# A change to a kernel

A Trainium2 kernel in raw Bass. Each change is traced through the code before it is run; then its result is given, and at the end why.

## The inputs

From the reference program:

~~~python
kernel_name = 'mk_gnn_resnorm_d2_gnn_r8_b1e5bc'
~~~

The reference program's inputs, by name, type and shape:

~~~text
x: float32 [6250, 128]
src: int32 [106250]
dst: int32 [106250]
edge_attr_64: float32 [106250, 64]
edge_weight: float32 [106250]
L0_gnn_w1: float32 [128, 128]
L0_gnn_w2: float32 [128, 128]
L0_gnn_a: float32 [1, 128]
L1_gnn_We1: float32 [64, 128]
L1_gnn_be1: float32 [128]
L1_gnn_We2: float32 [128, 128]
L1_gnn_be2: float32 [128]
L1_gnn_Wt: float32 [1, 128]
L1_gnn_bt: float32 [128]
L1_gnn_Wn1: float32 [256, 128]
L1_gnn_bn1: float32 [128]
L1_gnn_Wn2: float32 [128, 128]
L1_gnn_bn2: float32 [128]
~~~

## The kernel

This version passes the check below. Parts that the changes do not touch are left out, as marked.

~~~python
from contextlib import ExitStack
import concourse.bass as bass
from concourse import mybir
ALU = mybir.AluOpType
ACT = mybir.ActivationFunctionType
F32 = mybir.dt.float32
BF16 = mybir.dt.bfloat16
I32 = mybir.dt.int32
P = 128
C = 128
NODES = 6250
EDGES = 106250
HEADS = 8
HC = C // HEADS
DC = HEADS + 1
EC = 64
NB = -(-NODES // P)
NCH = 7
NC = NB // NCH
QE = 512
NQ = -(-EDGES // QE)
QP = NQ // 2
TAIL = EDGES - (NQ - 1) * QE
GQ, GT = 3, 12
NG = -(-NQ // GQ)
RG = 4
LASTQ = NQ - (NG - 1) * GQ
W = 64
NP = 6400
HALO = 2
BT = GT + 2 * HALO
LT_TILES = (NG - 1) * GT + BT
NO_NODE = 30000
BIG = float(2 ** 100)
EPS = 1e-5
RB = 4
assert NCH * NC == NB and 2 * QP == NQ and NQ % RB == 0
def is_int(v):
    return isinstance(v, int)
def need(eng, sem, value):
    if is_int(value) and value <= 0:
        return
    eng.wait_ge(sem, value)
def build(nc, x, src, dst, attr, ew, w1, w2, a, We1, be1, We2, be2, Wt, bt, Wn1, bn1, Wn2, bn2,
          hi_d, y_d, rel_d, scan_d, out):
    with ExitStack() as ctx:
        def sb(name, shape, dt=F32):
            return ctx.enter_context(nc.sbuf_tensor(name, shape, dt))
        def sem(name):
            return ctx.enter_context(nc.semaphore(name))
        T = sb("T", [P, 2 * NB, 3, C], BF16)
        acc = sb("acc", [P, 2, NP])
        L = sb("L", [P, RG, BT * HEADS])
        G = sb("G", [P, RG, GT * C])
        Dbc = sb("Dbc", [P, RG, GT * P], BF16)
        ohT = sb("ohT", [P, GQ, QE], BF16)
        oh = sb("oh", [P, GT * W])
        msg = sb("msg", [P, GT * C])
        V = sb("V", [P, GQ, QE])
        E = sb("E", [P, GQ, QE])
        Dsc = sb("Dsc", [BT, RG, P + 1])
        X16 = sb("X16", [BT, P])
        link = sb("link", [P, P + 1])
# ... lines 64 to 67 left out
        XM = sb("XM", [P, P])
        EXT = sb("EXT", [P, P])
        EXs = sb("EXs", [P, GT, DC])
        R64 = sb("R64", [P, NQ * 4])
        IDX = sb("IDX", [P, NQ * 4], I32)
        idx = sb("idx", [P, RG, GT], I32)
        baseR = sb("baseR", [1, NQ], I32)
        tabR = sb("tabR", [1, NQ], I32)
# ... lines 76 to 88 left out
        wN2 = sb("wN2", [P, C])
        bn1B = sb("bn1B", [P, C])
        bn2R = sb("bn2R", [1, C])
        st = sb("st", [P, NCH, 6])
        mv = sb("mv", [P, 2, NCH, 2])
        ve = sb("ve", [P, 2, NCH])
        sd = sb("sd", [P, 2, NCH])
        rs = sb("rs", [P, 2, NCH])
        nm = sb("nm", [P, 2, NCH])
        rd = sb("rd", [P, NCH, HEADS])
        TF = T[:, :, :, :].rearrange("p b k c -> p (b k c)").bitcast(F32)
        xN = TF[:, 0:NB * C].rearrange("p (b c) -> p b c", b=NB)
        xT = acc[:, 0, :]
        oh2 = acc[:, 1, 0:2 * QE]
        hjr = acc[:, 1, 2 * QE:2 * QE + 4 * 2 * C].rearrange("p (r b c) -> p r b c", r=4, b=2)
        D4i = G[0:QP, 0, 0:2 * QE].bitcast(I32).rearrange("p (k e) -> p k e", k=2)
        S4i = G[0:QP, 1, 0:2 * QE].bitcast(I32).rearrange("p (k e) -> p k e", k=2)
        D4 = G[0:QP, 2, 0:2 * QE].rearrange("p (k e) -> p k e", k=2)
        S4 = msg[0:QP, 0:2 * QE].rearrange("p (k e) -> p k e", k=2)
        DR = V[0:QP, 0:2, :]
        DS = oh2[0:QP, 0:2 * QE].rearrange("p (k e) -> p k e", k=2)
        P4i = E[0:QP, 0:2, :].bitcast(I32)
        D128 = Dbc[0:QP, 0, 0:2 * QE].rearrange("p (k e) -> p k e", k=2)
        B64i = sb("B64i", [QP, 2], I32)
        B64 = sb("B64", [QP, 2])
        front = oh[0:HALO, 0:P]
        back = oh[0:16, P:2 * P]
        hiS = G[:, 3, 0:8 * C].rearrange("p (r b c) -> p r b c", r=4, b=2)
        X1 = TF[:, 0:NB * C].rearrange("p (b c) -> p b c", b=NB)
        T2 = TF[:, NB * C:3 * NB * C]
        CW = NCH * C
        def chunk_buffers(at):
            return [T2[:, (at + i) * CW:(at + i + 1) * CW].rearrange("p (b c) -> p b c", b=NCH) for i in range(2)]
        xc = chunk_buffers(0)
        xs = chunk_buffers(2)
        yS = chunk_buffers(4)
        x1T = T2[:, 6 * CW:7 * CW]
        T3 = T2[:, 7 * CW:2 * NB * C]
        Yb = T3[:, 0:RB * QE].rearrange("p (r c) -> p r c", r=RB)
        ewB = T3[:, RB * QE:2 * RB * QE].rearrange("p (r c) -> p r c", r=RB)
        atB = T3[:, 2 * RB * QE:2 * RB * QE + RB * 4 * EC].rearrange("p (r c) -> p r c", r=RB)
        atS = msg[0:EC, 0:QE]
        r1S = msg[:, QE:2 * QE]
        twS = G[:, 0, 0:QE]
        efS = G[:, 0, QE:2 * QE]
        zS = G[:, 1, 0:QE]
        hS = G[:, 1, QE:2 * QE]
        ohB = G[:, 2, 0:4 * W]
        accH = acc[:, 0, :]
        accD = acc[0:DC, 1, :]
        ps = [ctx.enter_context(nc.psum_tensor(f"ps{i}", [P, 512], F32)) for i in range(8)]
        s_w = sem("weights_loaded")
        s_col = sem("columns_loaded")
        s_x = sem("x_loaded")
        s_fill = sem("fills_done")
        s_e = sem("edge_lists_loaded")
        s_row = sem("base_row_loaded")
        s_own = sem("vector_steps")
        s_tab = sem("block_columns_made")
        s_c = sem("constants_made")
        s_c2 = sem("constants_step")
        s_p = sem("prologue_vector_steps")
        s_xt = sem("x_transposed")
        s_xtc = sem("x_transposed_copied")
        s_hh = sem("projections_ready")
        s_hic = sem("hi_copied")
        s_h1 = sem("hj_first_parts")
        s_hr = sem("hj_remainders")
        s_h2 = sem("hj_second_parts")
        s_h3 = sem("hj_third_parts")
        s_odd = sem("odd_blocks_copied")
        s_hw = [sem(f"hi_written_{i}") for i in range(4)]
        s_et = sem("edge_lists_transposed")
        s_etc = sem("edge_lists_copied")
        s_sw = sem("scan_lists_written")
        s_zero = sem("accumulators_cleared")
        s_idx = sem("indices_staged")
        s_g = [sem(f"rows_gathered_{i}") for i in range(RG)]
        s_db = [sem(f"block_destinations_loaded_{i}") for i in range(RG)]
        s_ds = [sem(f"scan_destinations_loaded_{i}") for i in range(RG)]
        s_ohT = sem("block_onehots_ready")
        s_u = sem("sums_ready")
        s_v = sem("scaled_sums_ready")
        s_lk = sem("leaky_ready")
        s_log = sem("logits_ready")
        s_lc = sem("logits_copied")
        s_lt = sem("logits_transposed")
        s_lx = sem("links_spread")
        s_mask = sem("links_ready")
        s_r1 = sem("first_scan_done")
        s_sh1 = sem("carry_down_ready")
        s_r2 = sem("second_scan_done")
        s_r3 = sem("third_scan_done")
        s_sh2 = sem("carry_up_ready")
        s_r4 = sem("fourth_scan_done")
        s_xm = sem("max_subtracted")
        s_exp = sem("exponentials_ready")
        s_ext = sem("exponentials_transposed")
        s_exs = sem("exponentials_copied")
        s_oh = sem("window_onehots_ready")
        s_msg = sem("messages_ready")
        s_agg = sem("aggregates_ready")
        s_acc = sem("aggregates_added")
        s_m = {n: sem("mid_" + n) for n in ("gT", "dmax", "rd", "gat", "xs", "st", "mv", "ve", "sd", "rs", "nm",
                                            "x1", "xT", "xTc", "y", "ys", "cl")}
        s_mx = [sem(f"mid_x_loaded_{i}") for i in range(2)]
        s_yw = [sem(f"y_written_{i}") for i in range(2)]
        s_gy = [sem(f"y_gathered_{i}") for i in range(RB)]
        s_at = [sem(f"attributes_loaded_{i}") for i in range(RB)]
        s_ew = [sem(f"edge_weights_loaded_{i}") for i in range(RB)]
        s_b = {n: sem("edge_" + n) for n in ("at", "atc", "h1", "r1", "ef", "tw", "efs", "z", "zs", "h", "oh",
                                             "agg", "acc", "idx", "cl")}
        s_f = {n: sem("last_" + n) for n in ("o", "xs", "st", "mv", "ve", "sd", "rs", "nm", "x1")}
        s_out = [sem(f"output_written_{i}") for i in range(2)]
        s_passed = {n: sem("waits_passed_" + n) for n in ("sp", "pool", "pe")}
        ctx.enter_context(nc.allow_non_contiguous_dma(reason="a few hundred words in all"))
        block = ctx.enter_context(nc.Block())
        def pair_of(pair, part, blocks):
            flat = T[:, :, :, :].rearrange("p b k c -> p b (k c)")
            if is_int(pair):
                return flat[:, 4 * pair:4 * pair + 2 * blocks:2, part * C:(part + 1) * C]
            return flat[:, bass.ds(4 * pair, blocks, 2), part * C:(part + 1) * C]
        def passed(eng, name):
            eng.sem_inc(s_passed[name], 1)
        def quads(g):
            return LASTQ if is_int(g) and g == NG - 1 else GQ
        def run_steps(eng, step):
            for g in range(RG):
                step(g, g % RG, g // RG)
            turns = (NG - 1 - RG) // RG - 1
            with eng.Fori(0, turns) as k:
                for i in range(RG):
                    step(RG * k + RG + i, i, k + 1)
            for g in range(RG + RG * turns, NG + 2):
                step(g, g % RG, g // RG)
        def stage(g, lag):
            if is_int(g):
                return g - lag if 0 <= g - lag < NG else None
            return g - lag
        def later(q, lag):
            if is_int(q):
                return q - lag if 0 <= q - lag < NQ else None
            return q - lag
        def slot(r, k, lag):
            d = r - lag
            return d % RB, k + d // RB
        def run_edges(eng, edge):
            for q in range(2 * RB):
                edge(q, q % RB, q // RB)
            with eng.Fori(2, NQ // RB - 1) as k:
                for r in range(RB):
                    edge(k * RB + r, r, k)
            for q in range(NQ - RB, NQ + 4):
                edge(q, q % RB, q // RB)
        @block.sync
        def _(sp):
            sp.dma_start(W12[:, 0:C], w1).then_inc(s_w, 16)
            sp.dma_start(W12[:, C:2 * C], w2).then_inc(s_w, 16)
            FB = NB - 1
# ... lines 248 to 286 left out
            with sp.Fori(0, NB // 8) as k:
                for r in range(4):
                    sp.wait_ge(s_hic, 4 * k + r + 1)
                    sp.dma_start(hi_d[bass.ds((k * 8 + r * 2) * P, 2 * P), :].rearrange("(b p) c -> p b c", p=P),
                                 hiS[:, r, :, :]).then_inc(s_hw[r], 16)
            sp.wait_ge(s_hic, NB // 2 + 1)
# ... lines 293 to 297 left out
            def step(g, s, n):
                f = stage(g, 0)
                if f is not None:
                    need(sp, s_ohT, GQ * (f - RG + 1))
                    cnt = quads(f) * QE
                    sp.dma_start(Dbc[:, s, 0:cnt],
                                 rel_d[bass.ds(f * (GQ * QE), cnt)].rearrange("(o e) -> o e", o=1)
                                 .to_broadcast([P, cnt])).then_inc(s_db[s], 16)
                    need(sp, s_lx, f - RG + 1)
                    passed(sp, "sp")
                    sp.dma_start(Dsc[:, s, :], bass.AP(scan_d.tensor, f * (GT * P), [[P, BT], [1, P + 1]])
                                 ).then_inc(s_ds[s], 16)
            run_steps(sp, step)
            sp.wait_ge(s_acc, 2 * NQ)
            def load_x(c):
                if c >= NC:
                    return
                need(sp, s_m["xs"], c - 1)
                b1 = min((c + 1) * NCH, FB)
                if b1 < (c + 1) * NCH:
                    sp.dma_start(xc[c % 2][0:NODES - FB * P, NCH - 1, :], x[FB * P:NODES, :]).then_inc(s_mx[c % 2], 16)
                sp.dma_start(xc[c % 2][:, 0:b1 - c * NCH, :],
                             x[c * CW:b1 * P, :].rearrange("(b p) c -> p b c", p=P)).then_inc(s_mx[c % 2], 16)
            load_x(0)
            load_x(1)
            for c in range(NC):
                sp.wait_ge(s_m["ys"], c + 1)
                sp.dma_start(y_d[c * CW:(c + 1) * CW, :].rearrange("(b p) c -> p b c", p=P),
                             yS[c % 2]).then_inc(s_yw[c % 2], 16)
                load_x(c + 2)
            def load(q, r, last=False):
                need(sp, s_b["at"], q - RB + 1)
                need(sp, s_b["tw"], q - RB + 1)
                if not last:
                    sp.dma_start(atB[:, r, :].rearrange("p (t c) -> p t c", c=EC),
                                 attr[bass.ds(q * QE, QE), :].rearrange("(t p) c -> p t c", p=P)).then_inc(s_at[r], 16)
                    sp.dma_start(ewB[:, r, :], ew[bass.ds(q * QE, QE)].rearrange("(o e) -> o e", o=1)
                                 .to_broadcast([P, QE])).then_inc(s_ew[r], 16)
                    return
                full = TAIL // P
                e0 = q * QE
                sp.wait_ge(s_b["cl"], 1)
                sp.dma_start(atB[:, r, 0:full * EC].rearrange("p (t c) -> p t c", c=EC),
                             attr[e0:e0 + full * P, :].rearrange("(t p) c -> p t c", p=P)).then_inc(s_at[r], 16)
                sp.dma_start(atB[0:TAIL - full * P, r, full * EC:(full + 1) * EC],
                             attr[e0 + full * P:EDGES, :]).then_inc(s_at[r], 16)
                sp.dma_start(ewB[:, r, 0:TAIL], ew[e0:EDGES].rearrange("(o e) -> o e", o=1)
                             .to_broadcast([P, TAIL])).then_inc(s_ew[r], 16)
            for q in range(RB):
                load(q, q)
            with sp.Fori(0, NQ // RB - 2) as k:
                for r in range(RB):
                    load(k * RB + RB + r, r)
            for q in range(NQ - RB, NQ):
                load(q, q % RB, q == NQ - 1)
            for c in range(NC):
                sp.wait_ge(s_f["x1"], c + 1)
                b1 = min((c + 1) * NCH, FB)
                sp.dma_start(out[c * CW:b1 * P, :].rearrange("(b p) c -> p b c", p=P),
                             yS[c % 2][:, 0:b1 - c * NCH, :]).then_inc(s_out[c % 2], 16)
            last = yS[(NC - 1) % 2]
            sp.dma_start(out[FB * P:NODES, :], last[0:NODES - FB * P, NCH - 1, :]).then_inc(s_out[(NC - 1) % 2], 16)
            sp.wait_ge(s_out[0], 16 * ((NC + 1) // 2 + NC % 2))
            sp.wait_ge(s_out[1], 16 * (NC // 2 + 1 - NC % 2))
        @block.gpsimd
        def _(pool):
            pool.memset(ident[:, :], 0.0).then_inc(s_c2, 1)
            pool.memset(down[:, :], 0.0).then_inc(s_c2, 1)
            pool.memset(up[:, :], 0.0).then_inc(s_c2, 1)
            pool.memset(Aw[:, :], 1.0).then_inc(s_c2, 1)
            pool.memset(X16[:, :], 1.0).then_inc(s_c2, 1)
            pool.iota(iotaI[:, :], [[1, W]], base=0, channel_multiplier=0).then_inc(s_c2, 1)
            pool.iota(pI[:, :], [[1, 1]], base=0, channel_multiplier=1).then_inc(s_c2, 1)
            pool.wait_ge(s_c2, 7)
            for m, off in ((ident, 0), (down, HEADS), (up, -HEADS)):
                pool.affine_select(out=m[:, :], in_=m[:, :], compare_op=ALU.not_equal, fill=1.0, base=off,
                                   pattern=[[-1, P]], channel_multiplier=1).then_inc(s_c, 1)
            pool.affine_select(out=Aw[:, :], in_=Aw[:, :], compare_op=ALU.is_ge, fill=0.0, base=0,
                               pattern=[[-HC, HEADS]], channel_multiplier=1).then_inc(s_c2, 1)
            pool.affine_select(out=X16[:, :], in_=X16[:, :], compare_op=ALU.is_ge, fill=0.0, base=0,
                               pattern=[[1, P]], channel_multiplier=-HEADS).then_inc(s_c2, 1)
            pool.wait_ge(s_c2, 9)
            pool.affine_select(out=X16[:, :], in_=X16[:, :], compare_op=ALU.is_ge, fill=0.0, base=HEADS - 1,
                               pattern=[[-1, P]], channel_multiplier=HEADS).then_inc(s_c, 1)
            pool.affine_select(out=Aw[:, :], in_=Aw[:, :], compare_op=ALU.is_ge, fill=0.0, base=HC - 1,
                               pattern=[[HC, HEADS]], channel_multiplier=-1).then_inc(s_c, 1)
            for i in range(4):
                pool.wait_ge(s_hw[i], 16 * (NB // 8 + (i == 0)))
            pool.wait_ge(s_etc, 16)
            pool.wait_ge(s_sw, 16 * 6)
            def step(g, s, n):
                f = stage(g, 0)
                if f is None:
                    return
                pool.wait_ge(s_idx, f + 1)
                need(pool, s_msg, f - RG + 1)
                passed(pool, "pool")
                for t in range(quads(f) * 4):
                    pool.indirect_dma_start(
                        out=G[:, s, t * C:(t + 1) * C], out_offset=None, in_=hi_d[:, :],
                        in_offset=bass.IndirectOffsetOnAxis(ap=idx[:, s, t:t + 1], axis=0)).then_inc(s_g[s], 16)
            run_steps(pool, step)
            pool.wait_ge(s_yw[0], 16 * ((NC + 1) // 2))
            pool.wait_ge(s_yw[1], 16 * (NC // 2))
            def gather_y(q, r):
                pool.wait_ge(s_b["idx"], q + 1)
                need(pool, s_b["zs"], q - RB + 1)
                passed(pool, "pool")
                for t in range(4):
                    pool.indirect_dma_start(
                        out=Yb[:, r, t * C:(t + 1) * C], out_offset=None, in_=y_d[:, :],
                        in_offset=bass.IndirectOffsetOnAxis(ap=idx[:, r, t:t + 1], axis=0)).then_inc(s_gy[r], 16)
            for q in range(RB):
                gather_y(q, q)
            with pool.Fori(0, NQ // RB - 1) as k:
                for r in range(RB):
                    gather_y(k * RB + RB + r, r)
        U = ps[0:3]
        Lp, LTp, EXp, AG = ps[3], ps[4], ps[5], ps[6:8]
        shp = EXp[:, P:P + 2]
        @block.scalar
        def _(act):
            for c in range(NC):
                act.wait_ge(s_xt, c + 1)
                for i, w_ in ((0, 4), (1, 3)):
                    act.activation(xT[:, c * CW + i * 512:c * CW + i * 512 + w_ * P], ps[i][:, 0:w_ * P],
                                   ACT.Copy).then_inc(s_xtc, 1)
            def second_part(pair, r, blocks=2):
                act.wait_ge(s_hr, pair + 1)
                act.activation(pair_of(pair, 1, blocks), hjr[:, r, 0:blocks, :], ACT.Copy).then_inc(s_h2, 1)
            def first_parts(pair, r, k, blocks=2):
                act.wait_ge(s_hh, pair + 1)
                need(act, s_hw[r], 16 * k)
                src_ = ps[2 + r][:, 0:blocks * 2 * C].rearrange("p (b h c) -> p b h c", b=blocks, h=2)
                act.activation(hiS[:, r, 0:blocks, :], src_[:, :, 0, :], ACT.Copy).then_inc(s_hic, 1)
                act.activation(pair_of(pair, 0, blocks), src_[:, :, 1, :], ACT.Copy).then_inc(s_h1, 1)
            for r in range(4):
                first_parts(r, r, 0)
                if r:
                    second_part(r - 1, r - 1)
            with act.Fori(1, NB // 8) as k:
                for r in range(4):
                    first_parts(4 * k + r, r, k)
                    second_part(4 * k + r - 1, (r - 1) % 4)
            first_parts(NB // 2, 0, NB // 8, 1)
            second_part(NB // 2 - 1, 3)
            second_part(NB // 2, 0, 1)
            def stage_idx(f, s):
                cnt = quads(f) * 4
                act.activation(idx[:, s, 0:cnt], IDX[:, bass.ds(f * GT, cnt)], ACT.Copy).then_inc(s_idx, 1)
            act.wait_ge(s_etc, 16)
            for f in range(RG):
                stage_idx(f, f)
            def step(g, s, n):
                f, b, p = stage(g, 0), stage(g, 1), stage(g, 2)
                nq = quads(f) if f is not None else 0
                def scaled(j):
                    if j >= nq:
                        return
                    act.wait_ge(s_u, f * GQ + j + 1)
                    need(act, s_lk, (f - 1) * GQ + j + 1)
                    act.activation(V[:, j, :], U[j][:, :], ACT.Copy, scale=0.3).then_inc(s_v, 1)
                def keep(of, at, j):
                    if of is None or j >= quads(of):
                        return
                    act.wait_ge(s_log, of * GQ + j + 1)
                    logit = Lp[:, j * 32:(j + 1) * 32]
                    half = HALO * HEADS
                    if j == 0 and (not is_int(of) or of):
                        act.activation(L[:, (at - 1) % RG, BT * HEADS - half:BT * HEADS], logit[:, 0:half], ACT.Copy)
                    if j == GQ - 1:
                        act.activation(L[:, (at + 1) % RG, 0:half], logit[:, half:2 * half], ACT.Copy)
                    act.activation(L[:, at, half + j * 32:half + (j + 1) * 32], logit, ACT.Copy).then_inc(s_lc, 1)
                scaled(0)
                if f is not None and (not is_int(f) or f + RG < NG):
                    stage_idx(f + RG, s)
                if p is not None:
                    act.wait_ge(s_ext, p + 1)
                    need(act, s_agg, GQ * p)
                    act.activation(EXs[:, :, 1:DC],
                                   EXp[:, HALO * HEADS:(HALO + GT) * HEADS].rearrange("p (t h) -> p t h", h=HEADS),
                                   ACT.Copy).then_inc(s_exs, 1)
                if b is not None:
                    act.wait_ge(s_lx, b + 1)
                    need(act, s_r4, b)
                    act.activation(link[:, :], LTp[:, P:2 * P + 1], ACT.Copy, scale=BIG).then_inc(s_mask, 1)
                keep(b, (s - 1) % RG, 2)
                scaled(1)
                keep(f, s, 0)
                scaled(2)
                keep(f, s, 1)
                if b is not None:
                    act.wait_ge(s_xm, b + 1)
                    need(act, s_ext, b)
                    act.activation(EXT[:, :], XM[:, :], ACT.Exp).then_inc(s_exp, 1)
            run_steps(act, step)
            def scale_rows(c, S, src_x, dst_x):
                act.wait_ge(S["nm"], c + 1)
                for i in range(NCH):
                    ins = act.activation(dst_x[:, i, :], src_x[:, i, :], ACT.Identity,
                                         bias=nm[:, c % 2, i:i + 1], scale=rs[:, c % 2, i:i + 1])
                ins.then_inc(S["x1"], 1)
            def deviation(c, S):
                act.wait_ge(S["ve"], c + 1)
                act.activation(sd[:, c % 2, :], ve[:, c % 2, :], ACT.Sqrt).then_inc(S["sd"], 1)
            for c in range(NC + 1):
                if c < NC:
                    deviation(c, s_m)
                if c >= 1:
                    act.wait_ge(s_m["xT"], c)
                    need(act, s_m["y"], c - 1)
                    act.activation(x1T[:, 0:512], ps[2][:, :], ACT.Copy).then_inc(s_m["xTc"], 1)
                    act.activation(x1T[:, 512:CW], ps[3][:, 0:CW - 512], ACT.Copy).then_inc(s_m["xTc"], 1)
                if c < NC:
                    scale_rows(c, s_m, xs[c % 2], X1[:, c * NCH:(c + 1) * NCH, :])
            def stage_b(q, r):
                act.activation(idx[:, r, 0:4], IDX[:, bass.ds(q * 4, 4)], ACT.Copy).then_inc(s_b["idx"], 1)
            for q in range(RB):
                stage_b(q, q)
            def edge(q, r, k):
                z, e, h = later(q, 3), later(q, 2), later(q, 1)
                if z is not None:
                    act.wait_ge(s_b["zs"], z + 1)
                    need(act, s_b["agg"], z)
                    act.activation(hS, zS, ACT.Relu).then_inc(s_b["h"], 1)
                    if not is_int(z) or z + RB < NQ:
                        stage_b(z + RB, (r - 3) % RB)
                if e is not None:
                    rr, kk = slot(r, k, 2)
                    act.wait_ge(s_ew[rr], 16 * (kk + 1))
                    need(act, s_b["efs"], e)
                    act.activation(twS, ewB[:, rr, :], ACT.Sigmoid, bias=cols[:, 4:5],
                                   scale=cols[:, 3:4]).then_inc(s_b["tw"], 1)
                if h is not None:
                    act.wait_ge(s_b["h1"], h + 1)
                    need(act, s_b["ef"], h)
                    act.activation(r1S, ps[1][:, :], ACT.Relu, bias=cols[:, 1:2]).then_inc(s_b["r1"], 1)
            run_edges(act, edge)
            for c in range(NC):
                deviation(c, s_f)
                need(act, s_out[c % 2], 16 * (c // 2))
                scale_rows(c, s_f, xs[c % 2], yS[c % 2])
        @block.vector
        def _(dve):
            steps = [0]
            def settled(ins):
                steps[0] += 1
                ins.then_inc(s_own, 1)
                dve.wait_ge(s_own, steps[0])
            dve.memset(xN[:, NB - 1, :], 0.0).then_inc(s_fill, 1)
            settled(dve.memset(P4i[:, :, :], NO_NODE))
            dve.memset(D4i[:, 1, :], NO_NODE).then_inc(s_fill, 1)
            dve.memset(S4i[:, 1, :], 0).then_inc(s_fill, 1)
            dve.memset(P4i[0:1, 0, 0:1], -1).then_inc(s_fill, 1)
            dve.memset(T[W:P, 2 * NB - 1, :, :], 0.0).then_inc(s_fill, 1)
            dve.memset(front, -1.0).then_inc(s_fill, 1)
            dve.memset(back, -1.0).then_inc(s_fill, 1)
            dve.memset(xT[:, NB * C:NP], 0.0).then_inc(s_fill, 1)
            dve.memset(L[:, :, :], 0.0).then_inc(s_fill, 1)
            dve.memset(EXs[:, :, 0:1], 1.0).then_inc(s_fill, 1)
            dve.wait_ge(s_c, 5)
            dve.wait_ge(s_c2, 7)
            dve.tensor_copy(iotaF[:, :], iotaI[:, :])
            dve.tensor_copy(pF[:, :], pI[:, :])
            dve.wait_ge(s_col, 16 * 11)
            dve.tensor_scalar(Aw[:, :], Aw[:, :], cols[:, 0:1], None, ALU.mult)
            dve.wait_ge(s_row, 16)
            settled(dve.tensor_scalar(tabR[:, :], baseR[:, :], -W, None, ALU.bitwise_and))
# ... lines 566 to 580 left out
            def remainder(pair, r, blocks=2):
                dve.wait_ge(s_h1, pair + 1)
                hj = ps[2 + r][:, 0:blocks * 2 * C].rearrange("p (b h c) -> p b h c", b=blocks, h=2)[:, :, 1, :]
                dve.tensor_tensor(hjr[:, r, 0:blocks, :], hj, pair_of(pair, 0, blocks),
                                  ALU.subtract).then_inc(s_hr, 1)
            def third_part(pair, r, blocks=2):
                dve.wait_ge(s_h2, pair + 1)
                dve.tensor_tensor(pair_of(pair, 2, blocks), hjr[:, r, 0:blocks, :], pair_of(pair, 1, blocks),
                                  ALU.subtract).then_inc(s_h3, 1)
# ... lines 590 to 604 left out
            def block_onehot(f, s, n, j):
                if j == 0:
                    dve.wait_ge(s_db[s], 16 * (n + 1))
                need(dve, s_u, (f - 1) * GQ + j + 1)
                dve.tensor_scalar(ohT[:, j, :], Dbc[:, s, j * QE:(j + 1) * QE], pF[:, 0:1], None,
                                  ALU.is_equal).then_inc(s_ohT, 1)
            for j in range(GQ):
                block_onehot(0, 0, 0, j)
            def step(g, s, n):
                f, b, p, nx = stage(g, 0), stage(g, 1), stage(g, 2), stage(g, -1)
                nq = quads(f) if f is not None else 0
                nxq = quads(nx) if nx is not None else 0
                def leaky(j):
                    if j >= nq:
                        return
                    dve.wait_ge(s_v, f * GQ + j + 1)
                    need(dve, s_log, (f - 1) * GQ + j + 1)
                    dve.tensor_tensor(E[:, j, :], U[j][:, :], V[:, j, :], ALU.max).then_inc(s_lk, 1)
                def add(j):
                    if p is None or j >= quads(p):
                        return
                    dve.wait_ge(s_agg, p * GQ + j + 1)
                    need(dve, s_acc, 2 * (p * GQ + j))
                    base = dve.value_load(baseR[0:1, bass.ds(p * GQ + j, 1)], min_val=0, max_val=NODES - 1)
                    w_ = acc[:, 0, bass.ds(base, W)]
                    dve.tensor_tensor(w_, AG[j % 2][:, 0:W], w_, ALU.add).then_inc(s_acc, 1)
                    w_ = accD[:, bass.ds(base, W)]
                    dve.tensor_tensor(w_, AG[j % 2][0:DC, W:2 * W], w_, ALU.add).then_inc(s_acc, 1)
                def nxt(j):
                    if j < nxq:
                        block_onehot(nx, (s + 1) % RG, n + (s + 1) // RG, j)
                leaky(0)
                nxt(0)
                if p is not None:
                    dve.wait_ge(s_exs, p + 1)
                    need(dve, s_agg, GQ * p)
                    cnt = quads(p) * 4
                    ex = EXp[:, HALO * HEADS:(HALO + cnt) * HEADS]
                    dve.tensor_tensor(msg[:, 0:cnt * C].rearrange("p (a c) -> p a c", c=HC),
                                      ex.unsqueeze(2).to_broadcast([P, cnt * HEADS, HC]),
                                      G[:, (s - 2) % RG, 0:cnt * C].rearrange("p (a c) -> p a c", c=HC),
                                      ALU.mult).then_inc(s_msg, 1)
                leaky(1)
# ... lines 648 to 672 left out
                if b is not None:
                    need(dve, s_agg, GQ * b)
                    cnt = quads(b) * 4
                    dve.tensor_tensor(oh[:, 0:cnt * W].rearrange("p (t n) -> p t n", n=W),
                                      iotaF[:, :].unsqueeze(1).to_broadcast([P, cnt, W]),
                                      R64[:, bass.ds(b * GT, cnt)].unsqueeze(2).to_broadcast([P, cnt, W]),
                                      ALU.is_equal).then_inc(s_oh, 1)
            run_steps(dve, step)
            def moments(c, S):
                dve.wait_ge(S["xs"], c + 1)
                for i in range(NCH):
                    ins = dve.bn_stats(st[:, i, :], xs[c % 2][:, i, :])
                ins.then_inc(S["st"], 1)
                dve.wait_ge(S["st"], c + 1)
                need(dve, S["x1"], c - 1)
                for i in range(NCH):
                    ins = dve.bn_aggr(mv[:, c % 2, i, :], st[:, i, :])
                ins.then_inc(S["mv"], 1)
                dve.wait_ge(S["mv"], c + 1)
                dve.tensor_scalar(ve[:, c % 2, :], mv[:, c % 2, :, 1], EPS, None, ALU.add).then_inc(S["ve"], 1)
            def factors(c, S):
                dve.wait_ge(S["sd"], c + 1)
                dve.reciprocal(rs[:, c % 2, :], sd[:, c % 2, :]).then_inc(S["rs"], 1)
                dve.wait_ge(S["rs"], c + 1)
                dve.scalar_tensor_tensor(out=nm[:, c % 2, :], in0=mv[:, c % 2, :, 0], scalar=-1.0,
                                         in1=rs[:, c % 2, :], op0=ALU.mult, op1=ALU.mult).then_inc(S["nm"], 1)
            BANKS = ((0, 4), (4, NCH - 4))
# ... lines 700 to 733 left out
            def edge(q, r, k):
                g4, z, e = later(q, 4), later(q, 3), later(q, 2)
                t = later(q, 0)
                if g4 is not None:
                    dve.wait_ge(s_b["agg"], g4 + 1)
                    need(dve, s_b["acc"], g4)
                    base = dve.value_load(baseR[0:1, bass.ds(g4, 1)], min_val=0, max_val=NODES - 1)
                    w_ = accH[:, bass.ds(base, W)]
                    dve.tensor_tensor(w_, ps[4][:, 0:W], w_, ALU.add).then_inc(s_b["acc"], 1)
                if z is not None:
                    rr, kk = slot(r, k, 3)
                    dve.wait_ge(s_gy[rr], 64 * (kk + 1))
                    dve.wait_ge(s_b["z"], z + 1)
                    need(dve, s_b["h"], z)
                    dve.tensor_tensor(zS, ps[3][:, :], Yb[:, rr, :], ALU.add).then_inc(s_b["zs"], 1)
                    need(dve, s_b["agg"], z)
                    dve.tensor_tensor(ohB.rearrange("p (t n) -> p t n", n=W),
                                      iotaF[:, :].unsqueeze(1).to_broadcast([P, 4, W]),
                                      R64[:, bass.ds(z * 4, 4)].unsqueeze(2).to_broadcast([P, 4, W]),
                                      ALU.is_equal).then_inc(s_b["oh"], 1)
                if e is not None:
                    dve.wait_ge(s_b["ef"], e + 1)
                    dve.wait_ge(s_b["tw"], e + 1)
                    need(dve, s_b["z"], e)
                    dve.scalar_tensor_tensor(out=efS, in0=ps[2][:, :], scalar=cols[:, 2:3], in1=twS,
                                             op0=ALU.add, op1=ALU.mult).then_inc(s_b["efs"], 1)
                if t is not None:
                    dve.wait_ge(s_b["at"], t + 1)
                    need(dve, s_b["h1"], t)
                    dve.tensor_copy(atS, ps[0][0:EC, :]).then_inc(s_b["atc"], 1)
                if is_int(q) and q == NQ - 2:
                    dve.wait_ge(s_b["tw"], NQ - RB)
                    dve.memset(atB[:, RB - 1, :], 0.0)
                    dve.memset(ewB[:, RB - 1, :], 0.0).then_inc(s_b["cl"], 1)
            run_edges(dve, edge)
            for c in range(NC + 1):
                if c < NC:
                    dve.wait_ge(s_f["o"], c + 1)
                    need(dve, s_f["x1"], c - 1)
                    for k, (b0, n) in enumerate(BANKS):
                        ins = dve.scalar_tensor_tensor(
                            out=xs[c % 2][:, b0:b0 + n, :].rearrange("p b c -> p (b c)"),
                            in0=X1[:, c * NCH + b0:c * NCH + b0 + n, :].rearrange("p b c -> p (b c)"), scalar=2.0,
                            in1=ps[2 * (c % 2) + k][:, 0:n * C], op0=ALU.mult, op1=ALU.add)
                    ins.then_inc(s_f["xs"], 1)
                    moments(c, s_f)
                    factors(c, s_f)
        @block.tensor
        def _(pe):
            pe.wait_ge(s_c, 5)
            pe.wait_ge(s_x, 16 * (NC + 1))
            for c in range(NC):
                need(pe, s_xtc, 2 * c)
                for i in range(NCH):
                    ins = pe.transpose(ps[i // 4][:, (i % 4) * P:(i % 4 + 1) * P], xN[:, c * NCH + i, :],
                                       ident[:, :])
                ins.then_inc(s_xt, 1)
            pe.wait_ge(s_p, 1)
            for i in range(16):
                lst, k, j = i // 8, i // 4 % 2, i % 4
                need(pe, s_etc, i - 1)
                pe.transpose(ps[6 + i % 2][:, 0:QP], (DR, S4)[lst][:, k, j * P:(j + 1) * P],
                             ident[0:QP, 0:QP]).then_inc(s_et, 1)
            pe.wait_ge(s_xtc, 2 * NC)
            pe.wait_ge(s_fill, 10)
            pe.wait_ge(s_w, 32)
            for b in range(NB):
                pair, r = b // 2, b // 2 % 4
                if b % 2 == 0:
                    need(pe, s_hr, pair - 3)
                c0 = b % 2 * 2 * C
                ins = pe.matmul(ps[2 + r][:, c0:c0 + 2 * C], xT[:, b * C:(b + 1) * C], W12[:, :],
                                start=True, stop=True)
                if b % 2 == 1 or b == NB - 1:
                    ins.then_inc(s_hh, 1)
            pe.wait_ge(s_hr, NB // 2 + 1)
            def step(g, s, n):
                f, b, p = stage(g, 0), stage(g, 1), stage(g, 2)
                nq = quads(f) if f is not None else 0
                def sums(j):
                    if j >= nq:
                        return
                    if j == 0:
                        pe.wait_ge(s_g[s], 192 * n + 64 * nq)
                    q = f * GQ + j
                    pe.wait_ge(s_ohT, q + 1)
                    need(pe, s_lk, (f - 1) * GQ + j + 1)
                    col = pe.value_load(tabR[0:1, bass.ds(q, 1)], min_val=0, max_val=(2 * NB - 1) * 3 * C)
                    for i in range(4):
                        t = 4 * j + i
                        pe.matmul(U[j][:, i * P:(i + 1) * P], G[:, s, t * C:(t + 1) * C], ident[:, :],
                                  is_transpose=True, start=(i == 0), stop=False, skip_group_check=True)
                    for part in range(3):
                        ins = pe.matmul(U[j][:, :], flatT[:, bass.ds(col + part * C, C)], ohT[:, j, :],
                                        start=False, stop=(part == 2), skip_group_check=True)
                    ins.then_inc(s_u, 1)
                def logits(of, j):
                    if of is None or j >= quads(of):
                        return
                    pe.wait_ge(s_lk, of * GQ + j + 1)
                    need(pe, s_lc, of * GQ + j)
                    for i in range(4):
                        c0 = j * 32 + i * HEADS
                        ins = pe.matmul(Lp[:, c0:c0 + HEADS], E[:, j, i * P:(i + 1) * P], Aw[:, :],
                                        start=True, stop=True)
                    ins.then_inc(s_log, 1)
                def aggregate(j):
                    if p is None or j >= quads(p):
                        return
                    if j == 0:
                        pe.wait_ge(s_oh, p + 1)
                        pe.wait_ge(s_msg, p + 1)
                        pe.wait_ge(s_exs, p + 1)
                    need(pe, s_acc, 2 * (p * GQ + j - (j > 0)))
                    for i in range(4):
                        t = 4 * j + i
                        pe.matmul(AG[j % 2][:, 0:W], msg[:, t * C:(t + 1) * C], oh[:, t * W:(t + 1) * W],
                                  start=(i == 0), stop=(i == 3))
                    for i in range(4):
                        t = 4 * j + i
                        ins = pe.matmul(AG[j % 2][0:DC, W:2 * W], EXs[:, t, :],
                                        oh[:, t * W:(t + 1) * W], start=(i == 0), stop=(i == 3))
                    ins.then_inc(s_agg, 1)
                sums(0)
                if p is not None:
                    pe.wait_ge(s_exp, p + 1)
                    need(pe, s_msg, p)
                    pe.transpose(EXp[:, 0:P], EXT[:, :], ident[:, :]).then_inc(s_ext, 1)
                bs, bn_ = (s - 1) % RG, n + (s - 1) // RG
                if b is not None:
                    pe.wait_ge(s_ds[bs], 16 * (bn_ + 1))
                    need(pe, s_xm, b)
                    pe.matmul(LTp[:, P:2 * P + 1], X16[:, :], Dsc[:, bs, :], start=True, stop=True).then_inc(s_lx, 1)
                logits(b, 2)
                sums(1)
                logits(f, 0)
                sums(2)
                if b is not None:
                    last = is_int(b) and b == NG - 1
                    pe.wait_ge(s_lc, NQ if last else (b + 1) * GQ + 1)
                    pe.wait_ge(s_mask, b + 1)
                    pe.transpose(LTp[:, 0:P], L[:, bs, :], ident[:, :]).then_inc(s_lt, 1)
                aggregate(0)
                if b is not None:
                    pe.wait_ge(s_r1, b + 1)
                    need(pe, s_msg, b)
                    pe.matmul(shp[:, 0:1], down[:, :], R1[:, P - 1:P], start=True, stop=True).then_inc(s_sh1, 1)
                logits(f, 1)
                aggregate(1)
                if b is not None:
                    pe.wait_ge(s_r3, b + 1)
                    pe.matmul(shp[:, 1:2], up[:, :], R3[:, 0:1], start=True, stop=True).then_inc(s_sh2, 1)
                aggregate(2)
            pe.wait_ge(s_tab, 1)
            pe.wait_ge(s_odd, 32)
            flatT = T[:, :, :, :].rearrange("p b k c -> p (b k c)")
            run_steps(pe, step)
            pe.wait_ge(s_acc, 2 * NQ)
            def bank(first, i):
                return ps[first + i // 4][:, (i % 4) * P:(i % 4 + 1) * P]
            for c in range(NC + 1):
# ... lines 895 to 913 left out
            def edge(q, r, k):
# ... lines 915 to 938 left out
                if t is not None:
                    last = is_int(t) and t == NQ - 1
                    pe.wait_ge(s_at[r], 16 * (k + 1) + 16 * last)
                    need(pe, s_b["atc"], t)
# ... lines 943 to 956 left out
_INS = ["x", "src", "dst", "edge_attr_64", "edge_weight", "L0_gnn_w1", "L0_gnn_w2", "L0_gnn_a", "L1_gnn_We1",
        "L1_gnn_be1", "L1_gnn_We2", "L1_gnn_be2", "L1_gnn_Wt", "L1_gnn_bt", "L1_gnn_Wn1", "L1_gnn_bn1",
        "L1_gnn_Wn2", "L1_gnn_bn2"]
def kernel(**inputs):
# ... lines 961 to 965 left out
    for name in _INS:
        v = np.ascontiguousarray(inputs[name])
        arrays[f"in_{name}"] = v
        args.append(nc.dram_tensor(f"in_{name}", v.shape, mybir.dt.from_np(v.dtype), kind="ExternalInput").ap())
    hi_d = nc.dram_tensor("hi_rows", (NB * P, C), F32, kind="Internal").ap()
    y_d = nc.dram_tensor("y_rows", (NB * P, C), F32, kind="Internal").ap()
    rel_d = nc.dram_tensor("block_destinations", (NQ * QE,), BF16, kind="Internal").ap()
    scan_d = nc.dram_tensor("scan_destinations", (HALO * P + NQ * QE + 16 * P,), F32, kind="Internal").ap()
    out = nc.dram_tensor("out", (NODES, C), F32, kind="ExternalOutput").ap()
# ... lines 975 to 978 left out
~~~

## The check

Each version is built for the chip and then run in the instruction-level simulator with its race detector on. The run must end, and the outputs must be finite and agree with the reference within bounds. A version can fail by a data race, a semaphore race, a deadlock, NaN or inf, wrong values, a read of memory that it has not written, or a refusal by the build. The simulator fills memory that was never written with NaN and refuses most reads of bytes that still belong to an earlier tile.

## Change 1, to the kernel above

~~~diff
--- before.py
+++ after.py
@@ -163,7 +163,7 @@
         s_sw = sem("scan_lists_written")
         s_zero = sem("accumulators_cleared")
         s_idx = sem("indices_staged")
-        s_g = [sem(f"rows_gathered_{i}") for i in range(RG)]
+        s_g = [[sem(f"rows_gathered_{i}_{j}") for j in range(GQ)] for i in range(RG)]
         s_db = [sem(f"block_destinations_loaded_{i}") for i in range(RG)]
         s_ds = [sem(f"scan_destinations_loaded_{i}") for i in range(RG)]
         s_ohT = sem("block_onehots_ready")
@@ -395,7 +395,7 @@
                 for t in range(quads(f) * 4):
                     pool.indirect_dma_start(
                         out=G[:, s, t * C:(t + 1) * C], out_offset=None, in_=hi_d[:, :],
-                        in_offset=bass.IndirectOffsetOnAxis(ap=idx[:, s, t:t + 1], axis=0)).then_inc(s_g[s], 16)
+                        in_offset=bass.IndirectOffsetOnAxis(ap=idx[:, s, t:t + 1], axis=0)).then_inc(s_g[s][t // 4], 16)
             run_steps(pool, step)
             pool.wait_ge(s_yw[0], 16 * ((NC + 1) // 2))
             pool.wait_ge(s_yw[1], 16 * (NC // 2))
@@ -469,8 +469,6 @@
                         act.activation(L[:, (at + 1) % RG, 0:half], logit[:, half:2 * half], ACT.Copy)
                     act.activation(L[:, at, half + j * 32:half + (j + 1) * 32], logit, ACT.Copy).then_inc(s_lc, 1)
                 scaled(0)
-                if f is not None and (not is_int(f) or f + RG < NG):
-                    stage_idx(f + RG, s)
                 if p is not None:
                     act.wait_ge(s_ext, p + 1)
                     need(act, s_agg, GQ * p)
@@ -485,6 +483,8 @@
                 scaled(1)
                 keep(f, s, 0)
                 scaled(2)
+                if f is not None and (not is_int(f) or f + RG < NG):
+                    stage_idx(f + RG, s)
                 keep(f, s, 1)
                 if b is not None:
                     act.wait_ge(s_xm, b + 1)
@@ -813,8 +813,7 @@
                 def sums(j):
                     if j >= nq:
                         return
-                    if j == 0:
-                        pe.wait_ge(s_g[s], 192 * n + 64 * nq)
+                    pe.wait_ge(s_g[s][j], 64 * (n + 1))
                     q = f * GQ + j
                     pe.wait_ge(s_ohT, q + 1)
                     need(pe, s_lk, (f - 1) * GQ + j + 1)
~~~

### Trace

1. Hunks in order.
   - `s_g` becomes a 4 by 3 table of semaphores, indexed by slot and quad.
   - The gather loop on `pool` now increments `s_g[s][t // 4]`.
   - In the `act` step, `stage_idx(f + RG, s)` leaves its place after `scaled(0)`.
   - It returns after `scaled(2)`, before `keep(f, s, 1)`. It touches `idx`, `IDX` and `s_idx`.
   - In `sums(j)` on `pe`, one wait for `192 * n + 64 * nq` at j=0 becomes `pe.wait_ge(s_g[s][j], 64 * (n + 1))` for each j.

2. Constants. NQ = ceil(106250/512) = 208, NG = ceil(208/3) = 70, LASTQ = 208 - 207 = 1. `run_steps` has turns = 65//4 - 1 = 15, so it covers g 0..3, a loop over 4..63, then 64..71. In the loop n is `k + 1`; for g=4, n=1, which is g // 4.

3. Do the counts match? Group 0, slot 0: t 0..3 raise `s_g[0][0]` by 64, t 4..7 `s_g[0][1]`, t 8..11 `s_g[0][2]`; the waits are for 64. Group 30, slot 2, n=7: eight uses of the slot give 512, and the wait is 512. Group 69, slot 1, n=17: only t 0..3 run, `s_g[1][0]` reaches 18*64 = 1152, the wait is 1152, and j=1,2 return at `if j >= nq`. Groups 1,5,...,69 are 18 groups. Exact throughout.

4. Can a wait be met by the wrong increments? Within a quad, 64 needs the full 16 from all four DMAs. For the next use of slot s, `pool` runs `need(pool, s_msg, f - RG + 1)`. For group f+4 this is f+1, so the messages of f are done. The `vector` engine makes those after `s_exs` f+1, which follows `s_ext` f+1 from the transpose in `pe` step f+2, behind all of `sums` of step f. No increment of the next round precedes a wait of this one.

5. Are the rows in `G` landed before every read? The transposes in `sums(j)` read tiles `4 * j + i`, exactly the four gathers counted by `s_g[s][j]`. The `msg` product reads all quads, and its wait on `s_exs` p+1 leads back through `s_ext` to `pe` step p+2. By then `pe` has passed all three waits of step p, or its single one for group 69, where the product reads only `cnt` = 4 tiles. Covered.

6. Is `idx[:, s, :]` overwritten while gathers of f still read it? At the old place only `s_u` ≥ 3f+1 was known, which under the new waits would cover only tiles 0..3. At the new place `scaled(2)` has executed `act.wait_ge(s_u, f * GQ + j + 1)`, that is 3f+3, raised by the last matmul of `sums(2)`, behind all three `s_g` waits. Could `scaled(2)` return early while staging still runs? Staging needs f+4 < 70, so f ≤ 65, and those groups have nq=3. In the loop `quads` gives GQ. The write is ordered.

7. Does later staging starve `pool`? Group f+4 needs `s_idx` ≥ f+5: four from the start plus f+1 from steps 0..f. It also needs `s_msg` f+1, made in step f+2, which comes later than the staging in step f. Between the two places `act` executes `keep(b, ..., 2)`, `scaled(1)`, `keep(f, s, 0)` and `scaled(2)`, none of which waits on group f+4. The EXs and link work before that concerns p and b. `pe` in step f awaits only groups f and older. No cycle.

8. First trip with all gathers outstanding: `pe` `sums(0)` may start with 64 on `s_g[0][0]`, then `logits(f, 0)` and `sums(2)` wait as their inputs arrive. `pool` issues all 12 without depending on `pe`, so the added waits finish.

9. Later phase: `stage_b` rewrites `idx[:, r, 0:4]` for r 0..3. The last users are groups 66..69, whose gathers are all waited by `pe`: three quads each for 66..68, one for 69. `act` passed `s_u` for them in `scaled`. Closed.

10. Do semaphores run out? The printed list comes to 126; the change adds 8, giving 134. The Trainium skill's overview gives 256 per NeuronCore. The reserved share and what Block takes are not shown; 134 leaves room unless about half is reserved.

11. Operand legality: the moved activation is unchanged, `t // 4` is a Python integer, and `64 * (n + 1)` has the form of `16 * (n + 1)` already used. Lines of the vector `step` and of `edge` and `kernel` are left out; no printed line uses `s_g` elsewhere.

12. Weighing: the riskiest access is the rewrite of `idx[:, s, :]` under quads 1 and 2 of the same group. It is closed by the `s_u` wait in `scaled(2)`, now ahead of it. Counts, reuse and progress all hold, so a clean run is expected; the remaining doubt is the semaphore budget.

Verdict before the run: it passes the check (chance of passing: 92 in 100).

### Result

The version passed the check.

## Why change 1 passed

A near version failed with a data race:

~~~text
RaceCondition: Single-core race (core 0)
WRITE(idx) without proper synchronization with prior op READ(idx) that updates rows_gathered_0_1 to 16, but this WRITE only waited on rows_gathered_0_1 >= 0.
Prior Instruction I-460 :  PL DMACopy out=[dt.float32@G_set+512:[[6144, 128], [1, 128]]] in=[dt.float32@hi_rows_set:[[128, 6272], [1, 128]], dt.int32@idx_set+4:[[48, 128], [1, 1]], R[Pool_last_index_458]] queue=qPoolDynamic mode=Copy oob_is_err=True cce_op=AluOpType.bypass single_packet=False ant_dge_precooked=False  update:S[rows_gathered_0_1]+=16
[cut]
~~~

From that version to this one:

~~~diff
--- before.py
+++ after.py
@@ -470,6 +470,4 @@
                     act.activation(L[:, at, half + j * 32:half + (j + 1) * 32], logit, ACT.Copy).then_inc(s_lc, 1)
                 scaled(0)
-                if f is not None and (not is_int(f) or f + RG < NG):
-                    stage_idx(f + RG, s)
                 if p is not None:
                     act.wait_ge(s_ext, p + 1)
@@ -486,4 +484,6 @@
                 keep(f, s, 0)
                 scaled(2)
+                if f is not None and (not is_int(f) or f + RG < NG):
+                    stage_idx(f + RG, s)
                 keep(f, s, 1)
                 if b is not None:
~~~

The easiest place to break is the reuse of `idx[:, s, :]`. `stage_idx(f + RG, s)` overwrites the offsets that the twelve gathers of group f read. The code orders the two through `s_g` to `pe`, then `s_u` to `act`.

In the kernel before the change, `sums(0)` waited for `192 * n + 64 * nq`, the whole group, so `s_u` at 3f+1 from `scaled(0)` covered all twelve gathers. With one semaphore per quad, that value covers only tiles 0..3.

The near version kept the staging after `scaled(0)`. The message names the pair's earlier half: a gather with `idx_set+4` into `G_set+512`, which is t=4 of slot 0, counted by `rows_gathered_0_1`. The `idx` write had waited for that semaphore only at 0. The writer's instruction is not printed; it is `stage_idx(f + RG, s)`, the only call that the diff moves, likely at f=0.

Here the staging follows `scaled(2)`, whose `act.wait_ge(s_u, f * GQ + j + 1)` asks for 3f+3. `pe` reaches that value only after `pe.wait_ge(s_g[s][j], 64 * (n + 1))` for j 0, 1 and 2. The rule, from the code and the message, is that an engine's rewrite must be ordered after the completion of every DMA that reads the bytes.

The trace in hindsight. The forecast was right. Step 6 decided it: it found that 3f+1 covers only tiles 0..3 and that 3f+3 in `scaled(2)` covers all three quads. The near version's message bears out the first half, and the pass the second.

Recounted: 70 groups, 15 turns, 18 uses of slot 1 giving 1152, 512 for group 30, 126 semaphores growing to 134.

Step 10 left a doubt about the reserved share of semaphores; the build's acceptance settles it. The pass also settles progress, argued in steps 7 and 8. Step 11 noted parts of the vector `step`, `edge` and `kernel` left out; the verdict assumed that they do not use `s_g`, and the pass agrees with that. Behaviour on a chip was not run.

To carry over. When one completion semaphore for a group of DMAs is split into several, recheck every overwrite of their source or offset buffers that relied on the first wait covering the whole group. The writer must now be ordered after all the parts whose bytes it overwrites, for example by a wait, or several waits together, that imply them.
